# A change to a kernel

A Trainium2 kernel in raw Bass. Each change is traced through the code before it is run; then its result is given, and at the end why.

## The inputs

The reference program's inputs, by name, type and shape:

~~~text
x: float32 [6250, 256]
src: int32 [200000]
dst: int32 [200000]
L0_gnn_W1: float32 [256, 256]
L0_gnn_att_src1: float32 [4, 64]
L0_gnn_att_dst1: float32 [4, 64]
L0_gnn_b1: float32 [256]
L0_gnn_W2: float32 [256, 256]
L0_gnn_att_src2: float32 [1, 256]
L0_gnn_att_dst2: float32 [1, 256]
L0_gnn_b2: float32 [256]
L0_ffn_gate_w: float32 [256, 8]
L0_ffn_gate_b: float32 [8]
L0_ffn_W1: float32 [8, 256, 512]
L0_ffn_b1: float32 [8, 512]
L0_ffn_W2: float32 [8, 512, 256]
L0_ffn_b2: float32 [8, 256]
~~~

## The kernel

This version passes the check below. Parts that the changes do not touch are left out, as marked.

~~~python
import concourse.bass as bass
from concourse import mybir
from contextlib import ExitStack
F32 = mybir.dt.float32
I32 = mybir.dt.int32
BF16 = mybir.dt.bfloat16
U32 = mybir.dt.uint32
ALU = mybir.AluOpType
ACT = mybir.ActivationFunctionType
AX = mybir.AxisListType
RMAX = bass.bass_isa.ReduceOp.max
P = 128
N = 6250
E = 200000
D = 256
HEADS = 4
HID = 512
EXPERTS = 8
NT = -(-N // P)
LAST = N - (NT - 1) * P
# ... lines 21 to 24 left out
ST = 8
SPLIT = 14
SETS = 4
PAIRS = (WINDOWS + NT - 1 + NT) // 2
STEPS = -(-2 * PAIRS // (SETS * ST)) * SETS
ITEMS = STEPS * ST
# ... lines 31 to 36 left out
SLOT_TILES = (2 * N + EXPERTS * (P - 1)) // P
SLOT_TILES += SLOT_TILES % 2
SLOTS = SLOT_TILES * P
CLEAR = -(-SLOTS // STEPS)
AHEAD = 2
class Done:
    def __init__(self, eng, sem, base=0):
        self.eng, self.sem, self.base, self.n = eng, sem, base, 0
    def then_wait(self, instruction, carrier=None, before=0):
        self.n += 1
        instruction.then_inc(self.sem, 1)
        self.eng.wait_ge(self.sem, self.base + self.n)
        if carrier is not None:
# ... lines 50 to 52 left out
        self.eng, self.ops, self.cell, self.sem = eng, vector_or_gpsimd, cell, sem
# ... lines 54 to 62 left out
        for way in range(ways):
# ... lines 64 to 66 left out
def number(step):
    return isinstance(step, int)
def early(step):
    return number(step) and step < 2
def build(nc, x, src, dst, w1, a_src1, a_dst1, b1, w2, a_src2, a_dst2, b2,
          gate_w, gate_b, fw1, fb1, fw2, fb2, out):
    with ExitStack() as ctx:
# ... lines 74 to 79 left out
        keep.minus_node = k("minus_node", [P, 1], F32)
# ... lines 81 to 84 left out
        keep.home = k("home", [P, NT], F32)
        keep.spare = k("spare_home", [P, SLOT_TILES], F32)
        keep.bank = [ctx.enter_context(nc.psum_tensor(f"bank{n}", [P, 512], F32)) for n in range(8)]
        keep.acc = k("acc", [P, NT + 1, D + HEADS], F32)
# ... lines 89 to 92 left out
        keep.loc_row = dram("loc_row", [BLOCKS * P, W], BF16)
        keep.tile_row = dram("tile_row", [BLOCKS, P], I32)
        keep.table = [dram("table1", [NT * P, D + HEADS], F32), dram("table2", [NT * P, D + 1], F32)]
        keep.x_padded = dram("x_padded", [NT * P, D], F32)
        keep.mid = dram("mid_x", [NT * P, D], F32)
        keep.sent = dram("sent", [STEPS * CLEAR, D + 1], F32)
        keep.back = dram("back", [(2 * NT + SLOT_TILES) * P, D], F32)
        keep.expert_row = dram("expert_row", [1, P], I32)
        with ExitStack() as edge_ctx:
            eb = keep.within(edge_ctx)
            eb.src_idx = eb.sb("src_idx", [P, ITEMS, G], I32)
            eb.dst_loc = eb.sb("dst_loc", [P, ITEMS, G], F32)
            eb.tile_of = eb.sb("tile_of", [1, BLOCKS * P], I32)
            eb.sd = eb.sb("sd", [P, NT, 2 * HEADS], F32)
            eb.du = eb.sb("du", [P, NT + 1, 2 * HEADS], F32)
            eb.du3 = eb.sb("du3", [P, NT + 1, 3, 2 * HEADS], BF16)
            eb.wx = eb.sb("wx", [P, 2, D + 2 * HEADS], F32)
# ... lines 110 to 115 stand in the diff
            shift_phase(nc, keep, eb, 1, HEADS)
            edge_phase(nc, keep, eb, 1, HEADS, b1=b1, x=x)
            shift_phase(nc, keep, eb, 2, 1)
            edge_phase(nc, keep, eb, 2, 1, b2=b2, gate_w=gate_w, clear=keep.sent)
        keep.clear_semaphores()
        with ExitStack() as ffn_ctx:
            fb = keep.within(ffn_ctx)
# ... lines 123 to 129 left out
            fb.table_of = fb.sb("expert_and_row_of", [1, 2 * SLOT_TILES], I32)
# ... lines 131 to 133 left out
class Buffers:
    def __init__(self, nc, ctx, sems=None):
        self.nc, self.ctx = nc, ctx
        self.sems = [] if sems is None else sems
    def within(self, ctx):
        return Buffers(self.nc, ctx, self.sems)
    def sb(self, name, shape, dt):
        return self.ctx.enter_context(self.nc.sbuf_tensor(name, shape, dt))
    def sem(self, name):
        self.sems.append(self.nc.alloc_semaphore(name=name))
        return self.sems[-1]
    def clear_semaphores(self):
        self.nc.clear_and_free_semaphores(list(self.sems))
        self.nc.all_engine_barrier()
        self.sems.clear()
def start_phase(nc, kp, eb, x, src, dst, weights):
    main = E // W
    rest = E - main * W
    rows = WROWS // SPLIT
    R = D + HEADS
    C = D + 2 * HEADS
    SETS = 4
    TURN_2, COPY_2, FOLD_2, KEEP_2 = 1, 2, 3, 4
# ... lines 157 to 162 stand in the diff
        firstf = b.sb("firstf", [rows, SPLIT], F32)
        pad_src = b.sb("pad_src", [1, WROWS * W - E], I32)
        pad_dst = b.sb("pad_dst", [1, WROWS * W - E], I32)
        low = b.sb("low", [P, NT + 1], F32)
        item = b.sb("item", [P, BLOCKS], F32)
        below = b.sb("below", [rows, NT + 1, SPLIT], F32)
        count = b.sb("count", [rows, NT + 1], F32)
# ... lines 170 to 197 left out
        xt = b.sb("xt", [P, XSETS + 1, D], F32)
# ... lines 199 to 235 left out
        xt_zeroed = b.sem("xt_zeroed")
# ... lines 237 to 251 left out
        place = lambda t: XSETS if t == NT - 1 else t % XSETS
        with nc.Block() as block:
            @block.gpsimd
            def _(pool):
                done = Done(pool, pool_done)
                done.then_wait(nc.gpsimd.memset(kp.ident[:, :], 0.0))
                nc.gpsimd.affine_select(out=kp.ident[:, :], in_=kp.ident[:, :], compare_op=ALU.not_equal, fill=1.0,
                                        base=0, pattern=[[-1, P]], channel_multiplier=1).then_inc(const_done, 1)
                nc.gpsimd.iota(kp.col[:, :], [[1, P]], base=0, channel_multiplier=0,
                               allow_small_or_imprecise_dtypes=True).then_inc(const_done, 1)
                nc.gpsimd.iota(kp.minus_node[:, :], [[0, 1]], base=0, channel_multiplier=-1,
                               allow_small_or_imprecise_dtypes=True).then_inc(const_done, 1)
                nc.gpsimd.iota(low[:, :], [[P, NT + 1]], base=0, channel_multiplier=0,
                               allow_small_or_imprecise_dtypes=True).then_inc(const_done, 1)
                nc.gpsimd.iota(item[:, :], [[P, BLOCKS]], base=0, channel_multiplier=1,
                               allow_small_or_imprecise_dtypes=True).then_inc(const_done, 1)
                nc.gpsimd.iota(low_key[:, 0:NT], [[P, NT]], base=0, channel_multiplier=0,
                               allow_small_or_imprecise_dtypes=True).then_inc(const_done, 1)
                nc.gpsimd.iota(low_key[:, NT:NT + 1], [[0, 1]], base=0, channel_multiplier=P,
                               allow_small_or_imprecise_dtypes=True).then_inc(const_done, 1)
                nc.gpsimd.iota(place_of[:, 0:1], [[0, 1]], base=-NT * P, channel_multiplier=P,
                               allow_small_or_imprecise_dtypes=True).then_inc(const_done, 1)
                nc.gpsimd.iota(tile_id[:, :], [[0, 1]], base=0, channel_multiplier=1,
                               allow_small_or_imprecise_dtypes=True).then_inc(const_done, 1)
                nc.gpsimd.iota(item_row[:, :], [[1, BLOCKS * P]], base=0, channel_multiplier=0,
                               allow_small_or_imprecise_dtypes=True).then_inc(const_done, 1)
                nc.gpsimd.iota(kp.node[:, :], [[0, 1]], base=0, channel_multiplier=1,
                               allow_small_or_imprecise_dtypes=True).then_inc(const_done, 1)
                nc.gpsimd.iota(kp.node_rows[:, :], [[0, 1]], base=0, channel_multiplier=P,
# ... lines 281 to 287 stand in the diff
                done.then_wait(nc.gpsimd.memset(kp.lower[:, :], 1.0))
                nc.gpsimd.affine_select(out=kp.lower[:, :], in_=kp.lower[:, :], compare_op=ALU.is_gt, fill=0.0,
                                        base=0, pattern=[[1, P]], channel_multiplier=-1).then_inc(const_done, 1)
                def gather(blk):
                    if blk >= 2:
                        pool.wait_ge(val_ready, 2 * (blk - 1))
                    for n, table in enumerate((kp.src_win, kp.dst_win)):
                        pool.indirect_dma_start(raw[:, blk % 2, n, :], None, table,
                                                bass.IndirectOffsetOnAxis(win_i[:, blk:blk + 1], 0)).then_inc(
                                                    raw_in[blk % 2], 16)
                def store(t):
                    pool.wait_ge(kept, t + 1)
                    pool.dma_start(kp.table[0][t * P:(t + 1) * P, :], kp.acc[:, t, 0:R]).then_inc(table_out, 16)
                for t in range(NT):
# ... lines 302 to 305 left out
                    if t in BLOCK_AT and BLOCK_AT.index(t) + 2 < BLOCKS:
                        gather(BLOCK_AT.index(t) + 2)
# ... lines 308 to 310 left out
            def _(sp):
                def load(t):
                    if t % 2 == 1:
                        return
                    if t >= XSETS:
                        sp.wait_ge(y_ready, min(t - XSETS + 2, NT))
                    pair = t // 2 % (XSETS // 2)
                    if t == NT - 1:
                        sp.dma_start(xt[0:LAST, XSETS, :], x[t * P:N, :]).then_inc(x_in[pair], 16)
                    else:
                        sp.dma_start(xt[:, place(t):place(t) + 2, :],
                                     x[t * P:(t + 2) * P, :].rearrange("(a p) d -> p a d", p=P)).then_inc(x_in[pair], 16)
                sp.wait_ge(xt_zeroed, 1)
                for t in range(SETS):
                    load(t)
# ... lines 326 to 333 left out
                for t in range(SETS, XSETS):
                    load(t)
# ... lines 336 to 342 left out
                for t in range(XSETS, NT):
                    load(t)
# ... lines 345 to 347 left out
                    if t - 9 in BLOCK_AT:
                        blk = BLOCK_AT.index(t - 9)
                        sp.wait_ge(loc_ready, blk + 1)
                        sp.dma_start(kp.loc_row[blk * P:(blk + 1) * P, :], loc16[:, blk % 2, :]
                                     ).then_inc(loc_written[blk % 2], 16)
                for blk in range(BLOCKS):
                    if BLOCK_AT[blk] + 9 >= NT:
                        sp.wait_ge(loc_ready, blk + 1)
                        sp.dma_start(kp.loc_row[blk * P:(blk + 1) * P, :], loc16[:, blk % 2, :]
# ... lines 357 to 364 left out
            def _(dve):
# ... lines 366 to 368 left out
                def begin_norm(t):
                    way = t % SETS
                    dve.wait_ge(x_in[t // 2 % (XSETS // 2)], (t // XSETS + 1) * 16)
                    first_done.then_wait(nc.vector.bn_stats(st[:, way, :], xt[:, place(t), :]))
                    nc.vector.bn_aggr(mv[:, way, :], st[:, way, :]).then_inc(var_ready, 1)
                def end_norm(t):
# ... lines 375 to 380 left out
                    ts(y[:, way, :], xt[:, place(t), :], mv[:, way, 0:1], rs[:, way:way + 1], ALU.subtract, ALU.mult
# ... lines 382 to 386 left out
                def widen_att():
# ... lines 388 to 391 left out
                    nc.vector.tensor_tensor(wide_vec[:, :].rearrange("r (h f) -> r h f", h=HEADS),
                                            vec[0][:, :].unsqueeze(1).to_broadcast([2 * HEADS, HEADS, D // HEADS]),
                                            own[:, :].unsqueeze(2).to_broadcast([2 * HEADS, HEADS, D // HEADS]),
# ... lines 395 to 406 left out
                def count_windows():
# ... lines 408 to 410 left out
                    done.then_wait(tt(below[:, :, :], firstf[:, :].unsqueeze(1).to_broadcast([rows, NT + 1, SPLIT]),
                                      low[0:rows, :].unsqueeze(2).to_broadcast([rows, NT + 1, SPLIT]), ALU.is_lt))
# ... lines 413 to 453 left out
                nc.vector.memset(xt[:, XSETS, :], 0.0).then_inc(xt_zeroed, 1)
# ... lines 455 to 459 left out
                nc.vector.memset(kp.acc[:, NT, :], 0.0)
# ... lines 461 to 471 left out
                for t in range(NT):
# ... lines 473 to 487 left out
                    if t in BLOCK_AT:
                        plan_block(BLOCK_AT.index(t))
            @block.tensor
            def _(pe):
# ... lines 492 to 568 left out
                for t in range(NT):
# ... lines 570 to 585 left out
                    if t in BLOCK_AT:
                        turn_block(BLOCK_AT.index(t))
            @block.scalar
            def _(act):
                def root(t):
                    act.wait_ge(var_ready, t + 1)
                    nc.scalar.activation(rs[:, t % SETS:t % SETS + 1], mv[:, t % SETS, 1:2], ACT.Sqrt, bias=eps[:, 0:1]
# ... lines 593 to 598 left out
                def keep(t):
                    act.wait_ge(product, t + 1)
                    nc.scalar.copy(kp.acc[:, t, 0:R], prod[t % 2][:, 0:R]).then_inc(kept, 1)
                    nc.scalar.copy(eb.sd[:, t, :], prod[t % 2][:, D:C]).then_inc(sd_kept, 1)
                def keep_block(blk):
                    act.wait_ge(plan_turned, blk + 1)
                    few = min(P, ITEMS - blk * P)
                    for n, dest in enumerate((eb.src_idx, eb.dst_loc)):
                        nc.scalar.copy(dest[:, blk * P:blk * P + few, 0],
                                       kp.bank[4 + 2 * (blk % 2) + n][:, 0:few]).then_inc(plan_stored, 1)
                for n, (w, a_src, a_dst) in enumerate(weights):
                    H = heads_of[n]
                    for c_ in range(2):
                        act.dma_start(wx[n][:, c_, 0:D], w[c_ * P:(c_ + 1) * P, :]).then_inc(w_in[n], 16)
# ... lines 613 to 618 stand in the diff
                root(2)
                copy_turned(1)
                for t in range(NT):
                    if t + 3 < NT:
                        root(t + 3)
# ... lines 624 to 629 stand in the diff
                    if t in BLOCK_AT:
                        keep_block(BLOCK_AT.index(t))
                act.wait_ge(plan_stored, 2 * BLOCKS)
                act.wait_ge(kept, NT)
                act.wait_ge(sd_kept, NT)
def shift_phase(nc, kp, eb, layer, heads):
    H = heads
    R = D + H
    with ExitStack() as ctx:
# ... lines 639 to 669 left out
        with nc.Block() as block:
            @block.gpsimd
            def _(pool):
                for s in range(AHEAD):
                    for n in range(ST):
                        pool.indirect_dma_start(eb.rows[:, s, n, 0:R], None, kp.table[layer - 1],
                                                bass.IndirectOffsetOnAxis(eb.src_idx[:, s * ST + n, 0:1], 0)
# ... lines 677 to 680 left out
                with pool.If(is_wide > 0):
                    met.after_waits(0)
                    with pool.Fori(0, ITEMS) as i:
                        pool.wait_ge(idx_ready, i + 1)
                        met.after_waits(i + 1)
                        for g in range(G):
                            pool.indirect_dma_start(row[:, g, :], None, kp.table[layer - 1],
                                                    bass.IndirectOffsetOnAxis(idx[:, g:g + 1], 0)).then_inc(row_in, 16)
# ... lines 689 to 716 left out
            def _(dve):
# ... lines 718 to 721 left out
                nc.vector.tensor_tensor(ends[0:LAST, 0:H], ends[0:LAST, 0:H], eb.sd[0:LAST, NT - 1, 0:H], ALU.max)
                done.then_wait(nc.vector.tensor_tensor(ends[0:LAST, H:2 * H], ends[0:LAST, H:2 * H],
                                                       eb.sd[0:LAST, NT - 1, 0:H], ALU.min))
# ... lines 725 to 736 left out
                done.then_wait(nc.vector.tensor_copy(
                    eb.seg[:, 0:NT, 0:H], all_ends[:, 0:H].unsqueeze(1).to_broadcast([P, NT, H])))
                dve.wait_ge(wide_ready, 1)
                is_wide = dve.value_load(wide[0:1, 0:1], min_val=0, max_val=1)
                with dve.If(is_wide > 0):
# ... lines 742 to 745 left out
                    with dve.Fori(0, ITEMS) as i:
                        slow.base, slow.n = i * (1 + 2 * G), 0
                        t = dve.value_load(eb.tile_of[0:1, bass.ds(i, 1)], min_val=0, max_val=NT)
                        slow.then_wait(nc.vector.tensor_tensor(
                            pen[:, :, :], kp.col[:, :].unsqueeze(1).to_broadcast([P, G, P]),
                            eb.dst_loc[:, i, :].unsqueeze(2).to_broadcast([P, G, P]), ALU.is_equal))
# ... lines 752 to 789 left out
                nc.vector.tensor_copy(kp.acc[:, 0:NT, D:D + H], ws[:, :, 0:H])
                own = kp.acc[:, 0:NT, 0:D].rearrange("p t (h f) -> p t h f", h=H)
                done.then_wait(nc.vector.tensor_tensor(
                    own, own, ws[:, :, 0:H].unsqueeze(3).to_broadcast([P, NT, H, D // H]), ALU.mult))
def edge_phase(nc, kp, eb, layer, heads, b1=None, x=None, b2=None, gate_w=None, clear=None):
    H = heads
    R = D + H
    table = kp.table[layer - 1]
    PIECES = 2
    PIECE = ST // PIECES
    PAIR = 2
# ... lines 801 to 807 stand in the diff
        idx = b.sb(f"idx_{layer}", [P, SETS, ST], I32)
# ... lines 809 to 815 stand in the diff
        rows_in = eb.rows_in[layer - 1]
        hit_ready = b.sem(f"hit_ready_{layer}")
        loc_in = [b.sem(f"loc_in{j}_{layer}") for j in range(2)]
        gap_ready = b.sem(f"gap_ready_{layer}")
        hit_t_ready = b.sem(f"hit_t_ready_{layer}")
        spread = b.sem(f"du_spread_{layer}")
        arg_done = b.sem(f"arg_dve_done_{layer}")
# ... lines 823 to 828 left out
        weight = kp.bank[0][:, 0:ST * H].rearrange("p (n h) -> p n h", n=ST)
        col = kp.bank[1][:, 0:P]
        du_edge = kp.bank[1][:, P:P + ST * 2 * H].rearrange("p (n c) -> p n c", n=ST)
# ... lines 832 to 844 left out
        yt = b.sb(f"tile_yt_{layer}", [P, D], F32)
        if first_layer:
            share = kp.bank[1][:, 448:448 + HEADS]
            bias = b.sb("b1_column", [P, 2], F32)
            minus_bias = b.sb("minus_b1", [P, 2], F32)
            neg = b.sb("tile_neg", [P, D], F32)
            signs_ready = b.sem("tile_signs_ready")
# ... lines 852 to 858 stand in the diff
            b2_all = kp.bank[1][:, 256:256 + D]
            gate = b.sb("gate", [P, 2, EXPERTS], F32)
            xt = b.sb("tile_x", [P, D], F32)
            mid = b.sb("tile_mid", [P, D], F32)
            st = b.sb("tile_st", [P, 6], F32)
            mv = b.sb("tile_mv", [P, 2], F32)
            rs = b.sb("tile_rs", [P, 2], F32)
# ... lines 866 to 877 left out
        def rides(turn, lag=LAG):
            return not number(turn) or turn >= lag
        zeros = b.sb(f"zeros_{layer}", [P, D + 1], F32)
        zeros_ready = b.sem(f"zeros_ready_{layer}")
        sent_zeroed = b.sem(f"sent_zeroed_{layer}")
        with nc.Block() as block:
            @block.sync
# ... lines 885 to 898 stand in the diff
                    t = tile_at(k)
                    sp.wait_ge(kept, k * 2 + 2)
                    sp.dma_start(kp.table[1][bass.ds(t * P, P), :], kp.acc[:, t, 0:D + 1]).then_inc(table_out, 16)
                def load_x(k):
                    t = tile_at(k)
                    if not number(k) or k >= 1:
                        sp.wait_ge(mid_begun, k)
                    sp.dma_start(xt[:, :], kp.x_padded[bass.ds(t * P, P), :]).then_inc(x_in, 16)
                def store_mid(k):
                    t = tile_at(k)
# ... lines 909 to 918 stand in the diff
                        load_x(turn - LAG)
                    if not first_layer and way == 2 and rides(turn, LAG + 1):
                        store_mid(turn - LAG - 1)
# ... lines 922 to 929 stand in the diff
                steps(sp, STEPS, step, SETS, peeled=PEELED)
                if first_layer:
# ... lines 932 to 950 stand in the diff
                        rows_freed = pool.snap(freed, min_val=2, max_val=2 * STEPS)
                    pool.wait_ge(idx_ready, s + 1 - AHEAD)
                    if not number(s):
                        pool.wait_ge(summed, rows_freed)
                        pool.reg_add(freed, freed, 2)
                    elif s >= SETS:
                        pool.wait_ge(summed, (s - SETS + 1) * 2)
                    for n in range(ST):
                        pool.indirect_dma_start(rows[:, way, n, 0:R], None, table,
                                                bass.IndirectOffsetOnAxis(idx[:, way, n:n + 1], 0)).then_inc(
                                                    rows_in[way], 16)
                steps(pool, STEPS, gather, SETS)
            @block.scalar
            def _(act):
                def stage(s, way, turn):
# ... lines 966 to 976 stand in the diff
                        act.wait_ge(spread, s - 1)
                    if not number(s) or s >= 4:
                        act.wait_ge(summed, (s - 3) * 2)
                    nc.scalar.activation(hit_t[:, way % 2, :, :].rearrange("p n e -> p (n e)"), gap[:, :], ACT.Relu,
                                         bias=kp.ones[:, 0:1], scale=-1.0).then_inc(hit_t_ready, 1)
                def weigh(s, way):
# ... lines 983 to 988 left out
                def tile_at(k):
                    return act.value_load(eb.order[0:1, bass.ds(k, 1)], min_val=0, max_val=NT - 1)
                def part_signs(k):
                    act.wait_ge(turned, k + 1)
                    for c in range(2):
                        half = slice(c * P, (c + 1) * P)
                        nc.scalar.activation(neg[:, half], side[:, half], ACT.Relu, bias=minus_bias[:, c:c + 1],
                                             scale=-1.0)
                        last = nc.scalar.activation(side[:, 256 + c * P:256 + (c + 1) * P], side[:, half], ACT.Relu,
                                                    bias=bias[:, c:c + 1])
# ... lines 999 to 1001 left out
                def keep_product(k):
                    t = tile_at(k)
                    act.wait_ge(product, k + 1)
                    nc.scalar.copy(kp.acc[:, t, 0:D + 1], side[:, 0:D + 1]).then_inc(kept, 1)
                    nc.scalar.copy(eb.sd[:, t, 0:2], side[:, D:D + 2]).then_inc(kept, 1)
                def share_sum(k):
                    t = tile_at(k)
                    act.wait_ge(share_ready, k + 1)
                    nc.scalar.activation(side[:, 256:256 + D], kp.acc[:, t, 0:D], ACT.Copy, scale=share[:, 0:1]
# ... lines 1011 to 1014 left out
                def keep_y(k):
                    t = tile_at(k)
                    act.wait_ge(turn_ready, k + 1)
                    nc.scalar.copy(kp.acc[:, t, 0:D], y[:, :]).then_inc(y_kept, 1)
# ... lines 1019 to 1024 left out
                def ride(way, turn):
                    if first_layer and way == 1 and rides(turn):
                        part_signs(turn - LAG)
                    if first_layer and way == 3 and rides(turn):
                        keep_product(turn - LAG)
                    if not first_layer and way == 0 and rides(turn, LAG + 1):
                        keep_logits(turn - LAG - 1)
                    if not first_layer and way == 0 and rides(turn):
                        share_sum(turn - LAG)
                    if not first_layer and way == 1 and rides(turn):
                        root(turn - LAG)
                    if not first_layer and way == 3 and rides(turn):
                        keep_y(turn - LAG)
                def step(s, way, turn):
# ... lines 1039 to 1045 stand in the diff
                for first in range(AHEAD, 3):
                    stage(first, first, 0)
                make_hit_t(0, 0, 0)
                make_hit_t(1, 1, 0)
                weigh(0, 0)
                steps(act, STEPS, step, SETS, peeled=PEELED)
                if first_layer:
# ... lines 1053 to 1064 left out
            def _(pe):
                t_regs = [pe.alloc_register(f"pe_tile{m}_{layer}") for m in range(ST)]
                def spread_du(s, way):
                    pe.load(t_regs, eb.tile_of[0:1, bass.ds(s * ST, ST)])
# ... lines 1069 to 1071 left out
                    for n in range(ST):
# ... lines 1073 to 1076 left out
                    if early(s):
# ... lines 1078 to 1087 left out
                def turn_tile(k):
                    pe.wait_ge(turn_ready, k + 1)
                    if not number(k) or k >= 1:
                        if first_layer:
# ... lines 1092 to 1095 left out
                def multiply(k):
                    pe.wait_ge(yt_ready, k + 1)
                    for c in range(2):
                        if first_layer:
# ... lines 1100 to 1104 left out
                def ride(way, turn):
                    if first_layer and way == 1 and rides(turn):
                        turn_tile(turn - LAG)
                    if first_layer and way == 3 and rides(turn):
                        multiply(turn - LAG)
                    if not first_layer and way == 0 and rides(turn, LAG + 1):
                        multiply(turn - LAG - 1)
                    if not first_layer and way == 3 and rides(turn):
                        turn_tile(turn - LAG)
                def step(s, way, turn):
                    ride(way, turn)
                    sum_rows(s, way, 0)
                    if not number(s) or s + 2 < STEPS:
# ... lines 1118 to 1121 left out
                if not first_layer:
                    pe.wait_ge(small_in, 32)
                steps(pe, STEPS, step, SETS, peeled=PEELED)
                if first_layer:
# ... lines 1126 to 1132 left out
            def _(dve):
                t_regs = [dve.alloc_register(f"dve_tile{m}_{layer}") for m in range(ST)]
                def make_hit(s, way, pair):
                    some = slice(pair * PAIR, (pair + 1) * PAIR)
                    nc.vector.tensor_tensor(
                        hit[:, way, some, :], col.unsqueeze(1).to_broadcast([P, PAIR, P]),
                        eb.dst_loc[:, bass.ds(s * ST + pair * PAIR, PAIR), :].to_broadcast([P, PAIR, P]),
                        ALU.is_equal).then_inc(hit_ready, 1)
                def keep_du(s, way):
                    if early(s):
# ... lines 1143 to 1147 left out
                    spread_out = du_bank[:, 0:ST * 6 * H].rearrange("p (n k c) -> p n c k", n=ST, k=3)
                    nc.vector.tensor_reduce(du_edge, spread_out, AX.X, ALU.add).then_inc(du_kept, 1)
                def make_arg(s, way, turn, stage):
                    a = arg[:, way % 2, :, :]
                    if stage == 0:
                        dve.wait_ge(du_kept, s + 1)
                        dve.wait_ge(rows_in[way], (turn + 1) * (16 * ST))
# ... lines 1155 to 1162 left out
                def scale_rows(s, way, piece):
# ... lines 1164 to 1167 left out
                    nc.vector.tensor_tensor(
                        r, r, weight[:, some, :].unsqueeze(3).to_broadcast([P, PIECE, H, D // H]), ALU.mult
                    ).then_inc(scaled, 1)
                def tiles_of(s):
                    dve.load(t_regs, eb.tile_of[0:1, bass.ds(s * ST, ST)])
                    return [dve.snap(t_regs[n], min_val=0, max_val=NT) for n in range(0, ST, PAIR)]
                def add_sum(s, m, tiles):
# ... lines 1175 to 1178 left out
                    nc.vector.tensor_tensor(kp.acc[:, t, 0:R], kp.acc[:, t, 0:R], sum_bank[m][:, 0:R], ALU.add
                                            ).then_inc(added, 1)
                def tile_at(k):
                    return dve.value_load(eb.order[0:1, bass.ds(k, 1)], min_val=0, max_val=NT - 1)
                def begin_share(k, t):
                    nc.vector.tensor_scalar(plus_tiny[:, 0:H], kp.acc[:, t, D:D + H], 1e-16, None, ALU.add
                                            ).then_inc(rest_done, 1)
                def end_share(k):
                    dve.wait_ge(rest_done, k + 1)
                    done = nc.vector.reciprocal(share, plus_tiny[:, 0:H])
                    done.then_inc(share_done if first_layer else share_ready, 1)
                def share_out(k, t):
# ... lines 1191 to 1193 left out
                    nc.vector.tensor_tensor(
                        y[:, :].rearrange("p (h f) -> p h f", h=H),
                        kp.acc[:, t, 0:D].rearrange("p (h f) -> p h f", h=H),
                        share.unsqueeze(2).to_broadcast([P, H, D // H]), ALU.mult).then_inc(turn_ready, 1)
# ... lines 1198 to 1203 left out
                def begin_mid(k):
# ... lines 1205 to 1208 left out
                    nc.vector.tensor_tensor(mid[:, :], xt[:, :], side[:, 256:256 + D], ALU.add).then_inc(mid_begun, 1)
# ... lines 1210 to 1227 left out
                def step(s, way, turn):
                    follows = not number(s) or s >= 1
                    ahead = not number(s) or s + 1 < STEPS
                    far = not number(s) or s + 2 < STEPS
# ... lines 1232 to 1234 left out
                    joins = first_layer and way == 2 and rides(turn)
                    mids = not first_layer and way == 1 and rides(turn)
                    norms = not first_layer and way == 2 and rides(turn)
# ... lines 1238 to 1256 left out
                    if shares and first_layer:
# ... lines 1258 to 1299 left out
                nc.vector.tensor_copy(col, kp.col[:, :]).then_inc(zeros_ready, 1)
                nc.vector.memset(zeros[:, :], 0.0).then_inc(zeros_ready, 1)
                dve.wait_ge(zeros_ready, 2)
                if first_layer:
                    dve.wait_ge(small_in, 16)
                    nc.vector.tensor_single_scalar(minus_bias[:, :], bias[:, :], -1.0, ALU.mult)
# ... lines 1306 to 1308 left out
                for first in range(2):
                    for pair in range(ST // PAIR):
                        make_hit(first, first, pair)
# ... lines 1312 to 1316 left out
                steps(dve, STEPS, step, SETS, peeled=PEELED)
                tiles = tiles_of(STEPS - 1)
                for m in range(2 * HALF):
                    add_sum(STEPS - 1, m, tiles)
                dve.wait_ge(added, 2 * HALF * STEPS)
                if first_layer:
# ... lines 1323 to 1336 left out
def expert_phase(nc, kp, fb, gate_b, fw1, fw2, fb1, fb2):
    X = EXPERTS
    T = SLOT_TILES
    HC = HID // P
    RING = 4
    FIRST = 8
    with ExitStack() as ctx:
        b = kp.within(ctx)
        xe = b.sb("xe", [P, 2, D + 1], F32)
        home = b.sb("xe_home", [P, RING], I32)
# ... lines 1347 to 1371 left out
        at = b.sb("slot_at", [P, NT, X], F32)
# ... lines 1373 to 1377 left out
        base = b.sb("base", [P, X], F32)
# ... lines 1379 to 1408 left out
        with nc.Block() as block:
            @block.sync
            def _(sp):
                sp.dma_start(gb[:, :], gate_b.unsqueeze(0).to_broadcast([P, X])).then_inc(gb_in, 16)
# ... lines 1413 to 1415 left out
                sp.dma_start(fb.b1[:, :, :], fb1.unsqueeze(0).to_broadcast([P, X, HID])).then_inc(fb.loads, 16)
                sp.dma_start(fb.b2[:, :, :], fb2.unsqueeze(0).to_broadcast([P, X, D])).then_inc(fb.loads, 16)
                def load(k, way, turn):
                    j, after = way % 2, (way + 7) // 2
                    row = sp.value_load(fb.table_of[0:1, bass.ds(k + T, 1)], min_val=0, max_val=(T - 1) * P)
                    if not early(k):
                        sp.wait_ge(x_turned, k - 1)
                        sp.wait_ge(home_ready, k - 1)
                    if not number(k) or turn * 4 + after < NT:
                        sp.wait_ge(second_sent[after % 4], (turn + after // 4 + 1) * 16)
                    sp.dma_start(xe[:, j, :], kp.sent[bass.ds(row, P), :]).then_inc(x_in[j], 16)
                def load_mid(t):
                    sp.dma_start(kp.acc[:, t, 0:D], kp.mid[bass.ds(t * P, P), :]).then_inc(mid_in, 16)
                def load_both(k, way, turn):
                    load(k, way, turn)
# ... lines 1431 to 1441 left out
                for k in range(turns * 8, T):
                    load(k, k % 8, k // 8)
# ... lines 1444 to 1446 left out
            @block.gpsimd
            def _(pool):
                def send_first(t):
                    few = LAST if t == NT - 1 else P
                    pool.indirect_dma_start(kp.sent, bass.IndirectOffsetOnAxis(fb.slot[0:few, 0, t:t + 1], 0),
                                            kp.acc[0:few, t, 0:D + 1], None).then_inc(first_sent[t % SENDS], 16)
# ... lines 1453 to 1459 stand in the diff
                        pool.wait_ge(second_sent[t % 4], 16 * (t // 4))
                    pool.indirect_dma_start(kp.sent, bass.IndirectOffsetOnAxis(fb.slot[0:few, 1, t:t + 1], 0),
                                            kp.acc[0:few, t, 0:D + 1], None).then_inc(second_sent[t % 4], 16)
                def send(t):
                    if t < NT:
                        send_second(t)
                    if t + SENDS < NT:
                        send_first(t + SENDS)
                def store(k):
# ... lines 1469 to 1471 left out
                    pool.indirect_dma_start(kp.back, bass.IndirectOffsetOnAxis(home[:, way:way + 1], 0),
# ... lines 1473 to 1485 left out
            def _(pe):
                def expert(k):
                    return pe.value_load(fb.table_of[0:1, bass.ds(k, 1)], min_val=0, max_val=EXPERTS - 1)
                def turn_x(k, j, pair):
                    pe.wait_ge(x_in[j], (pair + 1) * 16)
                    if not early(k):
# ... lines 1492 to 1496 left out
                def up(k, j, pair):
                    pe.wait_ge(xet_ready, k + 1)
                    if not early(k):
# ... lines 1500 to 1505 left out
                def turn_h(k, j, pair):
                    pe.wait_ge(gelu_ready, k + 1)
                    if not early(k):
# ... lines 1509 to 1513 left out
                def down(k, j, pair):
                    pe.wait_ge(hidt_ready, k + 1)
                    if not early(k):
# ... lines 1517 to 1538 left out
                def step(k, j, pair):
                    if not number(k) or k + 1 < T:
                        up(k + 1, 1 - j, pair + j)
                    if not number(k) or k + 2 < T:
                        turn_x(k + 2, j, pair + 1)
                    turn_h(k, j, pair)
                    if not number(k) or k >= 1:
                        down(k - 1, 1 - j, pair - 1 + j)
# ... lines 1547 to 1549 left out
            def _(dve):
                def expert(k):
                    return dve.value_load(fb.table_of[0:1, bass.ds(k, 1)], min_val=0, max_val=EXPERTS - 1)
                def bias_h(k, j):
                    e = expert(k)
                    dve.wait_ge(up_done, k + 1)
                    if not early(k):
# ... lines 1557 to 1559 left out
                def copy_h(k, j):
                    dve.wait_ge(h_turned, k + 1)
                    if not early(k):
                        dve.wait_ge(down_done, k - 1)
                    nc.vector.tensor_copy(hidt[:, j, :], kp.bank[4 + j][:, :]).then_inc(hidt_ready, 1)
                def bias_y(k, j, pair):
                    e = expert(k)
                    dve.wait_ge(down_done, k + 1)
                    if not early(k):
                        dve.wait_ge(y_out[j], pair * 16)
                    nc.vector.tensor_tensor(ye[:, j, :], kp.bank[6 + j][:, 0:D], fb.b2[:, e, :], ALU.add
                                            ).then_inc(y_ready, 1)
                def find_home(k, way, turn):
                    j, pair = way % 2, turn * 2 + way // 2
                    dve.wait_ge(x_in[j], (pair + 1) * 16)
                    if not number(k) or k >= RING:
                        dve.wait_ge(y_out[j], (pair - 1) * 16)
                    nc.vector.tensor_scalar(home[:, way:way + 1], xe[:, j, D:D + 1],
                                            kp.spare[:, k:k + 1] if number(k) else kp.spare[:, bass.ds(k, 1)], None, ALU.max
# ... lines 1579 to 1581 left out
                over_e = lambda a: a.unsqueeze(2).to_broadcast([P, NT, X])
                over_t = lambda a: a.unsqueeze(1).to_broadcast([P, NT, X])
                nc.vector.memset(zero[:, :], 0.0)
                dve.wait_ge(gb_in, 16)
                nc.vector.tensor_copy(kp.acc[:, 0:NT, D], kp.home[:, :]).then_inc(homes_ready, 1)
# ... lines 1587 to 1603 left out
                done.then_wait(ts(valid[:, :], kp.node[:, :], float(LAST), None, ALU.is_lt))
# ... lines 1605 to 1617 left out
                done.then_wait(tt(base[:, :], last_tile[:, :], n_f[:, :], ALU.subtract))
                done.then_wait(ts(base[:, :], base[:, :], float(P), None, ALU.mult))
                done.then_wait(tt(at[:, :, :], cum[:, :, :], tot[:, :, :], ALU.subtract))
                done.then_wait(tt(at[:, :, :], at[:, :, :], over_t(base[:, :]), ALU.add))
                done.then_wait(tt(at[:, :, :].rearrange("p t e -> p (t e)"),
                                  at[:, :, :].rearrange("p t e -> p (t e)"), kp.bank[0][:, 0:NT * X], ALU.add))
                for a in range(2):
                    done.then_wait(tt(tmp[:, :, :], at[:, :, :], one[:, a, :, :], ALU.mult))
# ... lines 1626 to 1631 left out
                tt(pick_own[:, 0, :], own[:, :], base[0:T, :], ALU.mult)
# ... lines 1633 to 1637 left out
                done.then_wait(tt(filled[:, :, :], cum[0:T, :, :], own[:, :].unsqueeze(1).to_broadcast([T, NT, X]),
# ... lines 1639 to 1659 left out
                def step(k, way, turn):
                    j, pair = way % 2, turn * 2 + way // 2
# ... lines 1662 to 1664 left out
                    if not number(k) or k >= 1:
                        bias_y(k - 1, 1 - j, pair - 1 + j)
# ... lines 1667 to 1671 left out
            def _(act):
                def copy_x(k, j):
                    act.wait_ge(x_turned, k + 1)
                    if not early(k):
# ... lines 1676 to 1684 left out
                def step(k, j, pair):
# ... lines 1686 to 1689 left out
def combine_phase(nc, kp, fb, out):
    with ExitStack() as ctx:
        b = kp.within(ctx)
        SETS = 7
        got = b.sb("got", [P, SETS, 2, D], F32)
        got_in = [b.sem(f"got_in{j}") for j in range(SETS)]
        weighed = b.sem("second_weighed")
        added = b.sem("first_added")
        ready = b.sem("out_ready")
        stored = b.sem("out_stored")
        few = lambda t: LAST if number(t) and t == NT - 1 else P
        at = lambda t, rows: slice(t * P, t * P + rows) if number(t) else bass.ds(t * P, P)
        with nc.Block() as block:
            @block.sync
            def _(sp):
# ... lines 1705 to 1712 stand in the diff
                def store(t, j, turn):
                    pool.wait_ge(ready, t + 1)
                    pool.dma_start(out[at(t, few(t)), :], kp.acc[0:few(t), t, 0:D]).then_inc(stored, 16)
                for t in range(NT):
                    store(t, t % SETS, t // SETS)
                pool.wait_ge(stored, 16 * NT)
# ... lines 1719 to 1725 stand in the diff
            @block.vector
# ... lines 1727 to 1733 stand in the diff
                    dve.wait_ge(added, t + 1)
                    nc.vector.tensor_tensor(m, m, got[0:few(t), j, 1, :], ALU.add).then_inc(ready, 1)
                steps(dve, NT, add, SETS)
_INS = ['x', 'src', 'dst', 'L0_gnn_W1', 'L0_gnn_att_src1', 'L0_gnn_att_dst1', 'L0_gnn_b1', 'L0_gnn_W2',
        'L0_gnn_att_src2', 'L0_gnn_att_dst2', 'L0_gnn_b2', 'L0_ffn_gate_w', 'L0_ffn_gate_b', 'L0_ffn_W1',
        'L0_ffn_b1', 'L0_ffn_W2', 'L0_ffn_b2']
def kernel(**inputs):
# ... lines 1741 to 1750 left out
    args.append(nc.dram_tensor("out_0", (N, D), _mybir.dt.float32, kind="ExternalOutput").ap())
# ... lines 1752 to 1754 left out
~~~

## The check

Each version is built for the chip and then run in the instruction-level simulator with its race detector on. The run must end, and the outputs must be finite and agree with the reference within bounds. A version can fail by a data race, a semaphore race, a deadlock, NaN or inf, wrong values, a read of memory that it has not written, or a refusal by the build. The simulator fills memory that was never written with NaN and refuses most reads of bytes that still belong to an earlier tile. The race detector takes semaphore waits and drains, with what follows from them, as order. Queue order serves between TensorE's matmuls and transposes, except in the row-tile case below; on another engine it does not order a compute instruction's write after an earlier compute instruction's read, whatever the distance. It also counts as data races, when nothing orders them, two engines on one PSUM bank and 32-partition quadrant, reads included; two matmuls from different row tiles of one tiling mode into one bank and quadrant; and two Pool instructions in which different Q7 cores both read or both write the same 16 partitions, the cores being counted from each operand's start partition. A wait on an engine's compute instruction covers its earlier compute instructions. Most reads of SBUF or PSUM bytes last written under another tensor's name are refused, padding included.

## Change 1, to the kernel above

~~~diff
--- before.py
+++ after.py
@@ -110,6 +110,7 @@
             eb.wx2 = eb.sb("wx2", [P, 2, D + 2], F32)
             eb.order = eb.sb("tile_order", [1, NT], I32)
             eb.seg = eb.sb("seg", [P, NT + 1, HEADS], F32)
+            eb.x_copied = eb.sem("x_copied")
             start_phase(nc, keep, eb, x, src, dst, ((w1, a_src1, a_dst1), (w2, a_src2, a_dst2)))
             eb.rows = eb.sb("rows", [P, SETS, ST, D + HEADS], F32)
             eb.rows_in = [[eb.sem(f"rows_in{j}_{layer}") for j in range(SETS)] for layer in (1, 2)]
@@ -157,6 +158,7 @@
     COUNT_AT, RANK_AT, ITEMS_AT = 3, 5, 9
     BLOCK_AT = [12 + 35 * blk // 12 for blk in range(BLOCKS)]
     XSETS = 8
+    COPY_AT = [20, 24, 28, 32, 36]
     with ExitStack() as ctx:
         b = kp.within(ctx)
         first = b.sb("first", [rows, SPLIT * W], I32)
@@ -281,7 +283,7 @@
                                allow_small_or_imprecise_dtypes=True).then_inc(const_done, 1)
                 nc.gpsimd.iota(kp.down[:, :], [[-1, EXPERTS]], base=EXPERTS, channel_multiplier=0,
                                allow_small_or_imprecise_dtypes=True).then_inc(const_done, 1)
-                nc.gpsimd.iota(kp.home[:, :], [[P, NT]], base=SLOT_TILES * P, channel_multiplier=1,
+                nc.gpsimd.iota(kp.home[:, :], [[2 * P, NT]], base=SLOT_TILES * P, channel_multiplier=2,
                                allow_small_or_imprecise_dtypes=True).then_inc(const_done, 1)
                 nc.gpsimd.iota(kp.spare[:, :], [[P, SLOT_TILES]], base=0, channel_multiplier=1,
                                allow_small_or_imprecise_dtypes=True).then_inc(const_done, 1)
@@ -613,6 +615,7 @@
                     for m, a in enumerate((a_src, a_dst)):
                         act.dma_start(vec[n][m * H:(m + 1) * H, :], a).then_inc(att_in[n], 16)
                 act.wait_ge(xt_zeroed, 2)
+                act.dma_start(kp.x_padded[N:NT * P, :], xt[LAST:P, XSETS, :]).then_inc(eb.x_copied, 16)
                 root(0)
                 root(1)
                 copy_turned(0)
@@ -624,6 +627,10 @@
                     keep(t)
                     if t + 2 < NT:
                         copy_turned(t + 2)
+                    if t in COPY_AT:
+                        few = N // len(COPY_AT)
+                        at = COPY_AT.index(t) * few
+                        act.dma_start(kp.x_padded[at:at + few, :], x[at:at + few, :]).then_inc(eb.x_copied, 16)
                     if t == ITEMS_AT + 1:
                         act.wait_ge(tile_turned, 1)
                         nc.scalar.copy(tile_i[:, :], kp.bank[5][0:BLOCKS, 0:P]).then_inc(tile_kept, 1)
@@ -801,7 +808,6 @@
     HALF = ST // PAIR // 2
     LAG = 4
     PEELED = LAG + 1
-    PER_TURN = N // 50
     first_layer = layer == 1
     with ExitStack() as ctx:
         b = kp.within(ctx)
@@ -809,7 +815,7 @@
         rows = eb.rows
         hit = b.sb(f"hit_{layer}", [P, SETS, ST, P], F32)
         hit_t = b.sb(f"hit_t_{layer}", [P, 2, ST, P], BF16)
-        loc = b.sb(f"loc_{layer}", [P, 2, ST * P], BF16)
+        loc = b.sb(f"loc_{layer}", [P, 2, 2, ST * P], BF16)
         gap = b.sb(f"gap_{layer}", [P, ST * P], BF16)
         arg = b.sb(f"arg_{layer}", [P, 2, ST, H], F32)
         idx_ready = b.sem(f"idx_ready_{layer}")
@@ -852,7 +858,6 @@
             share_done = b.sem("tile_share_done")
             exp_ready = b.sem("tile_exp_ready")
             table_out = b.sem("table2_out")
-            x_copied = b.sem("x_copied")
         else:
             share = b.sb("tile_share", [P, 1], F32)[:, 0:1]
             b2_row = b.sb("b2_row", [P, D], F32)
@@ -885,14 +890,10 @@
             def _(sp):
                 if clear is not None:
                     sp.wait_ge(zeros_ready, 2)
-                def load(s, way, turn):
-                    if not early(s):
-                        sp.wait_ge(gap_ready, s - 1)
-                    step_rows = kp.loc_row[bass.ds(s * ST, ST), :]
-                    sp.dma_start(loc[:, way, :], step_rows.rearrange("i w -> (i w)").unsqueeze(0).to_broadcast(
-                        [P, ST * P])).then_inc(loc_in[way], 16)
-                    if clear is not None:
-                        sp.dma_start(clear[bass.ds(s * CLEAR, CLEAR), :], zeros[0:CLEAR, :]).then_inc(sent_zeroed, 16)
+                def clear_rows(s):
+                    sp.dma_start(clear[bass.ds(s * CLEAR, 2 * CLEAR), :].rearrange("(a p) f -> p a f", a=2),
+                                 zeros[0:CLEAR, :].unsqueeze(1).to_broadcast([CLEAR, 2, D + 1])
+                                 ).then_inc(sent_zeroed, 16)
                 def tile_at(k):
                     return sp.value_load(eb.order[0:1, bass.ds(k, 1)], min_val=0, max_val=NT - 1)
                 def store_table(k):
@@ -909,10 +910,10 @@
                     sp.wait_ge(mid_ready, k + 1)
                     sp.dma_start(kp.mid[bass.ds(t * P, P), :], mid[:, :]).then_inc(mid_out, 16)
                 def step(s, way, turn):
-                    load(s, way % 2, turn * 2 + way // 2)
-                    if first_layer and way == 0 and (not number(turn) or 1 <= turn <= N // PER_TURN):
-                        sp.dma_start(kp.x_padded[bass.ds((turn - 1) * PER_TURN, PER_TURN), :],
-                                     x[bass.ds((turn - 1) * PER_TURN, PER_TURN), :]).then_inc(x_copied, 16)
+                    if clear is not None and way % 2 == 0:
+                        if not number(s) or s >= SETS:
+                            sp.wait_ge(gap_ready, s - 2)
+                        clear_rows(s)
                     if first_layer and way == 3 and rides(turn, LAG + 1):
                         store_table(turn - LAG - 1)
                     if not first_layer and way == 1 and rides(turn):
@@ -922,8 +923,6 @@
                 with nc.allow_non_contiguous_dma(reason="a bias along the partitions; gate weights, 8 columns"):
                     if first_layer:
                         sp.dma_start(bias[:, :], b1.rearrange("(c p) -> p c", p=P)).then_inc(small_in, 16)
-                        sp.wait_ge(zeros_ready, 2)
-                        sp.dma_start(kp.x_padded[N:NT * P, :], zeros[0:NT * P - N, 0:D]).then_inc(x_copied, 16)
                     else:
                         sp.dma_start(gate[:, :, :], gate_w.rearrange("(c p) e -> p c e", p=P)).then_inc(small_in, 16)
                         sp.dma_start(b2_row[:, :], b2.unsqueeze(0).to_broadcast([P, D])).then_inc(small_in, 16)
@@ -932,19 +931,28 @@
                     for k in range(NT - 2, NT):
                         store_table(k)
                     sp.wait_ge(table_out, 16 * NT)
-                    sp.wait_ge(x_copied, 16 * (N // PER_TURN + 1))
+                    sp.wait_ge(eb.x_copied, 16 * 6)
                 else:
                     load_x(NT - 1)
                     store_mid(NT - 2)
                     store_mid(NT - 1)
                     sp.wait_ge(mid_out, 16 * NT)
                 if clear is not None:
-                    sp.wait_ge(sent_zeroed, 16 * STEPS)
+                    sp.wait_ge(sent_zeroed, 8 * STEPS)
             @block.gpsimd
             def _(pool):
                 freed = pool.alloc_register(f"pool_rows_freed_{layer}")
                 pool.reg_mov(freed, 2)
+                def load_loc(s, way):
+                    if not number(s) or s >= SETS:
+                        pool.wait_ge(gap_ready, s - 2)
+                    two_steps = kp.loc_row[bass.ds(s * ST, 2 * ST), :]
+                    pool.dma_start(loc[:, way // 2, :, :].rearrange("p a e -> p (a e)"),
+                                    two_steps.rearrange("i w -> (i w)").unsqueeze(0).to_broadcast([P, 2 * ST * P])
+                                  ).then_inc(loc_in[way // 2], 16)
                 def gather(s, way, turn):
+                    if way % 2 == 0:
+                        load_loc(s, way)
                     if number(s) and s < AHEAD:
                         return
                     if not number(s):
@@ -966,11 +974,11 @@
                     if not number(s) or s >= SETS:
                         act.wait_ge(rows_in[way], turn * (16 * ST))
                     nc.scalar.copy(idx[:, way, :], eb.src_idx[:, bass.ds(s * ST, ST), 0]).then_inc(idx_ready, 1)
-                def make_hit_t(s, way, pair):
-                    act.wait_ge(loc_in[way % 2], (pair + 1) * 16)
+                def make_hit_t(s, way, turn):
+                    act.wait_ge(loc_in[way // 2], (turn + 1) * 16)
                     if not number(s) or s >= 1:
                         act.wait_ge(hit_t_ready, s)
-                    nc.scalar.activation(gap[:, :], loc[:, way % 2, :], ACT.Abs, bias=kp.minus_node[:, 0:1]
+                    nc.scalar.activation(gap[:, :], loc[:, way // 2, way % 2, :], ACT.Abs, bias=kp.minus_node[:, 0:1]
                                          ).then_inc(gap_ready, 1)
                     act.wait_ge(gap_ready, s + 1)
                     if number(s) and 2 <= s < 4:
@@ -1039,7 +1047,7 @@
                     if not number(s) or s + 3 < STEPS:
                         stage(s + 3, (way + 3) % SETS, turn + (way + 3) // SETS)
                     if not number(s) or s + 2 < STEPS:
-                        make_hit_t(s + 2, (way + 2) % SETS, turn * 2 + (way + 2) // 2)
+                        make_hit_t(s + 2, (way + 2) % SETS, turn + (way + 2) // SETS)
                     if not number(s) or s + 1 < STEPS:
                         weigh(s + 1, (way + 1) % SETS)
                     ride(way, turn)
@@ -1453,7 +1461,7 @@
                 def send_second(t):
                     few = LAST if t == NT - 1 else P
                     pool.wait_ge(first_sent[t % SENDS], 16 * (t // SENDS + 1))
-                    nc.gpsimd.iota(kp.acc[:, t, D:D + 1], [[0, 1]], base=(SLOT_TILES + NT + t) * P, channel_multiplier=1,
+                    nc.gpsimd.iota(kp.acc[:, t, D:D + 1], [[0, 1]], base=(SLOT_TILES + 2 * t) * P + 1, channel_multiplier=2,
                                    allow_small_or_imprecise_dtypes=True).then_inc(home_moved, 1)
                     pool.wait_ge(home_moved, t + 1)
                     if t >= 4:
@@ -1705,8 +1713,9 @@
                 def load(t, j, turn):
                     if not number(t) or t >= SETS:
                         sp.wait_ge(ready, t - SETS + 1)
-                    for a in range(2):
-                        sp.dma_start(got[0:few(t), j, a, :], kp.back[bass.ds((t + a * NT + SLOT_TILES) * P, few(t)), :]).then_inc(got_in[j], 16)
+                    sp.dma_start(got[0:few(t), j, :, :],
+                                 kp.back[bass.ds((2 * t + SLOT_TILES) * P, 2 * few(t)), :].rearrange(
+                                     "(p a) d -> p a d", a=2)).then_inc(got_in[j], 16)
                 steps(sp, NT, load, SETS)
             @block.gpsimd
             def _(pool):
@@ -1719,7 +1728,7 @@
             @block.scalar
             def _(act):
                 def weigh(t, j, turn):
-                    act.wait_ge(got_in[j], (turn + 1) * 32)
+                    act.wait_ge(got_in[j], (turn + 1) * 16)
                     nc.scalar.activation(got[0:few(t), j, 1, :], got[0:few(t), j, 1, :], ACT.Copy,
                                          scale=fb.pick[0:few(t), t, 1:2]).then_inc(weighed, 1)
                 steps(act, NT, weigh, SETS)
@@ -1727,7 +1736,7 @@
             def _(dve):
                 def add(t, j, turn):
                     m = kp.acc[0:few(t), t, 0:D]
-                    dve.wait_ge(got_in[j], (turn + 1) * 32)
+                    dve.wait_ge(got_in[j], (turn + 1) * 16)
                     nc.vector.scalar_tensor_tensor(m, got[0:few(t), j, 0, :], fb.pick[0:few(t), t, 0:1], m, ALU.mult, ALU.add
                                                    ).then_inc(added, 1)
                     dve.wait_ge(weighed, t + 1)
~~~

### Trace

1. The hunks in order:
 - `eb.x_copied` becomes a semaphore of the edge scope.
 - `COPY_AT` holds five tile numbers.
 - `kp.home` is now an iota of step 2P and multiplier 2.
 - Scalar queue: a DMA `xt[LAST:P, XSETS, :]` to the tail of `x_padded`, then five DRAM copies in the t loop.
 - `PER_TURN` goes. `loc` becomes [P, 2, 2, ST*P]. The old `x_copied` goes.
 - SP: `load` is replaced by `clear_rows` on even ways. The x copies and the tail write from `zeros` go. The final waits change.
 - Pool: `load_loc` on even ways.
 - Scalar: `make_hit_t` takes a turn.
 - Expert phase: the second home's iota has base `(SLOT_TILES + 2 * t) * P + 1` and multiplier 2.
 - Combine: one load per tile; `got_in` waits count 16.

2. Constants. NT = 49 and LAST = 6250 - 6144 = 106. SLOT_TILES = (12500 + 1016) // 128 = 105, made even as 106, so SLOTS = 13568. W and WINDOWS are left out. STEPS is a multiple of SETS = 4 by its formula, hence even.

3. Copies of x. `few = N // len(COPY_AT)` is 1250, `at` is 0, 1250, ..., 5000, and the last copy ends at 6250. The tail is 6272 - 6250 = 22 rows, and partitions 106..127 are 22 rows of 256 floats. Six DMAs give 96, and SP waits `16 * 6` at the end of edge phase 1, before `load_x` in phase 2. All six are HBM or SBUF to HBM with no cast, legal on the scalar queue. Only the full total is waited for, so sharing one semaphore is harmless. Content closes.

4. Is the tail source written? `nc.vector.memset(xt[:, XSETS, :], 0.0).then_inc(xt_zeroed, 1)` writes it, and the DMA follows `act.wait_ge(xt_zeroed, 2)`. The second increment is left out. SP's load for t = 48 writes only `xt[0:LAST, XSETS, :]`, so it is disjoint from rows 106..127. The normalisation only reads them. Within the block this closes.

5. Does `xt` outlive the DMA that reads it? `xt = b.sb("xt", ...)` belongs to the `ExitStack` inside `start_phase`, while `eb.x_copied` is first waited for by SP after the last step of edge phase 1. The printed end of the scalar block waits for `plan_stored`, `kept` and `sd_kept`, all compute semaphores. None depends on the tail DMA. No other wait can name this semaphore, because it is new and every new line is in the diff. The Trainium skill's DMA page says the ordering a kernel author has is the completion semaphore, and that nothing orders DMAs across the 16 engines. Its PSUM page describes a drain as waiting for the engine to go idle, which is not the completion of a DMA. So at the close of the block the read of `xt` is still open.

6. Are those bytes written before the wait? After `start_phase`, `eb.rows` takes 4*8*260*4 = 33280 bytes of the released space. Edge phase 1 adds `hit` 16384, `hit_t` 4096, `loc` 8192 and `gap` 2048, together 64000 bytes, plus `arg`, `zeros`, `yt`, `neg` and others. `xt` lies behind `first`, `pad_src`, `pad_dst`, `below` and unprinted buffers, with slot 8 another 8192 bytes in. The exact offset cannot be formed, but a place under the 64000 bytes is likely. Partitions 106..127 are covered by `rows` (Pool gathers into all 128), by `hit` (vector) and by `loc` (a broadcast DMA to P partitions). All of these are written before SP reaches its `eb.x_copied` wait. The old code read `zeros`, a buffer of edge phase 1 itself, and waited before leaving the phase. The suspicion stays open as an unordered write after a DMA read.

7. `load_loc` on Pool. The non-integer path uses `freed` starting at 2, which equals (s - 4 + 1) * 2 at s = 4, so the dynamic part begins at s = 4. At s = 0 slot 0 is loaded and at s = 2 slot 1. At s = 4 Pool waits `gap_ready` >= 2, so both halves of slot 0 have been read. The last pair is s = STEPS-2, rows up to ITEMS, inside `loc_row`, as ITEMS <= BLOCKS*P. Destination and source both have 2*ST*P = 2048 bf16 elements per partition. `loc_row` was stored in the start phase; its last wait is among left-out lines.

8. Reader side. `make_hit_t(s + 2, (way + 2) % SETS, turn + (way + 2) // SETS)`: for s = 2, way 2, turn 0 it handles step 4 with way 0 and turn 1, and waits `loc_in[0]` >= 32. Step 5 waits the same 32. The next increment of `loc_in[0]` comes from s = 8, after `gap_ready` >= 6, which needs steps 4 and 5 to have passed their waits. No semaphore race.

9. Can Pool's order deadlock? The load for step 4 sits behind gather 3, which needs `idx_ready` >= 2; the staging of steps 0 and 1 precedes this. In steady state the scalar engine at even s needs load s+2, behind gather s+1. That gather needs `summed` >= 2(s-2), the sums of steps up to s-3, whose weights were made by scalar step s-4. It also needs `idx_ready` >= s, already staged. There is no cycle in the printed lines.

10. Clearing. `clear_rows(s)` for even s covers rows s*CLEAR to (s+2)*CLEAR, ending at STEPS*CLEAR. `(a p) f -> p a f` matches [CLEAR, 2, D+1]. SP has waited `zeros_ready` >= 2. STEPS/2 DMAs of 16 give `8 * STEPS`. Closed. In layer 1 `zeros` is no longer read, so the removed wait protected only the removed DMA.

11. Homes. First: 13568 + 256t + 2p. Second: (106 + 2t)*128 + 1 + 2p, the adjacent odd row. At t = 48, p = 127 it is 26111, and `back` has (98 + 106)*128 = 26112 rows. The maximum with `kp.spare` (at most 13567) still selects the home. All values are exact in float32.

12. Combine. The load reads 2*few rows from (2t + 106)*128 as `(p a) d`, so row 2p + a lands in `got[p, j, a]`. At t = 0 these are rows 13568 onwards, and for t = 48 with few = 106 they are the 212 rows written. One DMA gives 16 per turn, matching both waits. Reuse waits `ready` >= t - 6. Closed.

13. Weighing. Counts, indices and values all agree. The one fault is step 5: the tail DMA reads a start-phase buffer whose bytes pass to edge buffers, with its semaphore waited for only after they are written. In time the DMA would be long over, so values should hold; the detector, which goes by waits, should report it. The remaining doubt is the offset of `xt` and what closing a block orders. The forecast is a data race.

Verdict before the run: it fails with a data race (chance of passing: 36 in 100).

### Result

The version failed with a data race.

~~~text
RaceCondition: Single-core race (core 0)
WRITE(loc_1) without proper synchronization with prior op READ(xt) that updates x_copied to 16, but this WRITE only waited on x_copied >= 0. Both are SDMA packets (numbered per (queue, engine) ring, over the whole run, in the order their producers registered them): prior is packets on HWDGE queue of Activation (qActDynamicHW) engines 0,1,2,3,4,5,6,7,8,9,10 (#8 on engine 0); current is packets on SWDGE queue 0 (qPoolDynamic) engines 0,1,2,3,4,5,6,7,8,9,10,11,12,13,14,15 (#92 on engine 0): different DMA queues, and nothing but a waited semaphore orders packets across queues. Remedy: wait the ear [cut]
Prior Instruction I-1509 : ACT DMACopy wait:S[xt_zeroed]>=2 out=[dt.float32@x_padded_set+1600000:[[256, 22], [1, 256]]] in=[dt.float32@xt_set+246272:[[2304, 22], [1, 256]]] queue=qActDynamicHW mode=Copy oob_is_err=True cce_op=AluOpType.bypass single_packet=False ant_dge_precooked=True  update:S[x_copied]+=16
Current Instruction I-2373 :  PL DMACopy out=[dt.bfloat16@loc_1_set+2048:[[4096, 128], [1, 2048]]] in=[dt.bfloat16@loc_row_set+2048:[[0, 128], [1, 2048]]] queue=qPoolDynamic mode=Copy oob_is_err=True cce_op=AluOpType.bypass single_packet=False ant_dge_precooked=False  update:S[loc_in1_1]+=16
~~~

## Trying a fix

Step 5 found it. The prior `READ(xt)` is the tail DMA, 22 rows from partition 106; the current `WRITE(loc_1)` is `load_loc` at s = 2, with x_copied at 0. The scalar queue needs a wait for 16 inside `start_phase`, before the first copy adds to the count.

~~~diff
--- before.py
+++ after.py
@@ -628,4 +628,6 @@
                     if t + 2 < NT:
                         copy_turned(t + 2)
+                    if t == COPY_AT[0]:
+                        act.wait_ge(eb.x_copied, 16)
                     if t in COPY_AT:
                         few = N // len(COPY_AT)
~~~

At t = 20 only the tail DMA has been issued on `eb.x_copied`, so 16 means its whole read of `xt` is over, and the block's end carries that to Pool. The five copies add later, and SP's wait for 96 still covers all six. No buffer or cycle of waits is added, since the tail DMA depends on nothing after it. The risk left is a second race hidden behind this one, in the moved loads of `loc` or in the paired homes. Chance of passing: 85 in 100.

The patched version passed the check.

The pass confirms that a wait for 16 inside the start block orders the tail's read of `xt` before `load_loc`. The patched version was not run on a chip. The patch cures the fault and keeps the five copies free to outlast the phase. At t = 20 the scalar queue stops if the tail DMA is still open. A wait for 96 at the end of the scalar block would also order it.

## Why change 1 failed

The deciding rule is in the message: nothing but a waited semaphore orders packets across queues. The Trainium skill's DMA page agrees that the completion semaphore is the ordering available. The kernel before the change kept to it: its tail DMA read `zeros`, edge phase 1's own buffer, and was awaited before that phase ended.

The hazard is real on a chip: nothing holds the write back until the read is over. A late read would directly alter only the 22 padding rows of `x_padded`. The failing version was not run on a chip, and whether those rows could reach the output rests on left-out lines.

The trace in hindsight. Step 5 decided it and holds. Step 6 gave the overlap as a likelihood, with `loc` among the writers; the message names `loc_1`, which settles that `xt` shares bytes with an edge buffer, though not the exact offset of `xt`. It also settles the doubt in step 13: the end of the block does not stand in for a wait on this open DMA of the scalar queue. The source offset 246272 is 106 * 2304 + 2048, which confirms partition 106 and slot 8. The sum of 64000 bytes recounts correctly, as do 96 and 26111. One reason in step 9 is false: `for first in range(AHEAD, 3)` begins the staging at step 2, so the `idx_ready` >= 2 of gather 3 stands for steps 2 and 3, not for steps 0 and 1. Step 3 is staged in scalar step 0, ahead of its `make_hit_t`, so the conclusion that there is no cycle is unaffected. The pass of the patched version supports the closures of steps 7 to 12 in the simulator, taken together.

To carry over. When a DMA is issued in one phase and its semaphore is awaited in a later one, check whether its SBUF source is released between the two. If it is, a wait for the DMA ordered before the first write of the released bytes keeps the two apart; inside the phase that owns the buffer is the simplest place for it.
